# Sync-engine granule loop rescheduled with its block actions trailing the splits, and the squared-hidden work moved later on GpSimd and Vector

A Trainium2 kernel in raw Bass, reviewed for correctness before it was run.

## The reference

~~~python
import numpy as np
import jax
import jax.numpy as jnp
def _softmax(x, axis=-1):
    return jax.nn.softmax(x, axis=axis)
def _gelu(x):
    return jax.nn.gelu(x, approximate=True)
def _silu(x):
    return jax.nn.silu(x)
def _sigmoid(x):
    return jax.nn.sigmoid(x)
def _layernorm(x, axis=-1, eps=1e-05):
    m = jnp.mean(x, axis=axis, keepdims=True)
    v = jnp.var(x, axis=axis, keepdims=True)
    return (x - m) / jnp.sqrt(v + eps)
def _scatter_add(tgt, idx, src, axis=0):
    return tgt.at[idx].add(src)
def _segment_sum(src, seg, n):
    return jax.ops.segment_sum(src, seg, n)
kernel_name = 'mk_prb_d1_jaxref_r4_38bd3c'
def setup_inputs(seed: int=0):
    np.random.seed(seed)
    _w = jnp.asarray
    def _L0_attn_setup():
        import jax, jax.numpy as jnp
        import numpy as np
        K_FACTOR = 0.5
        key = jax.random.key(seed)
        k1, k2, k3, k4 = jax.random.split(key, 4)
        B, S, H, I = (1, 512, 1024, 2752)
        x = jax.random.normal(k1, (B, S, H), dtype=jnp.float32)
        w_gate = jax.random.normal(k2, (I, H), dtype=jnp.float32) * 0.02
        w_up = jax.random.normal(k3, (I, H), dtype=jnp.float32) * 0.02
        w_down = jax.random.normal(k4, (H, I), dtype=jnp.float32) * 0.02
        return {'x': x, 'w_gate': w_gate, 'w_up': w_up, 'w_down': w_down}
    _L0_attn_in = _L0_attn_setup()
    def _L0_ffn_setup():
        import jax, jax.numpy as jnp
        import numpy as np
        HID, INT, LAT, NE, K = (1024, 2048, 512, 8, 2)
        LN_EPS = 1e-05
        def _layernorm(x, gamma, beta):
            mu = jnp.mean(x, axis=-1, keepdims=True)
            var = jnp.var(x, axis=-1, keepdims=True)
            return (x - mu) * jax.lax.rsqrt(var + LN_EPS) * gamma + beta
        key = jax.random.key(seed)
        ks = jax.random.split(key, 8)
        s = lambda d: 1.0 / np.sqrt(d)
        return {'hidden_states': jax.random.normal(ks[0], (4, 512, HID), jnp.float32), 'gate_w': jax.random.normal(ks[1], (HID, NE), jnp.float32) * s(HID), 'up_w': jax.random.normal(ks[2], (HID, INT), jnp.float32) * s(HID), 'down_w': jax.random.normal(ks[3], (INT, HID), jnp.float32) * s(INT), 'fc1_w': jax.random.normal(ks[4], (HID, LAT), jnp.float32) * s(HID), 'fc2_w': jax.random.normal(ks[5], (LAT, HID), jnp.float32) * s(LAT), 'expert_w': jax.random.normal(ks[6], (LAT, LAT), jnp.float32), 'ln_gamma': jnp.ones((HID,), jnp.float32), 'ln_beta': jnp.zeros((HID,), jnp.float32)}
    _L0_ffn_in = _L0_ffn_setup()
    _d = {'L0_attn_x': _L0_attn_in['x'], 'L0_attn_w_gate': _L0_attn_in['w_gate'], 'L0_attn_w_up': _L0_attn_in['w_up'], 'L0_attn_w_down': _L0_attn_in['w_down'], 'L0_ffn_gate_w': _L0_ffn_in['gate_w'], 'L0_ffn_up_w': _L0_ffn_in['up_w'], 'L0_ffn_down_w': _L0_ffn_in['down_w'], 'L0_ffn_fc1_w': _L0_ffn_in['fc1_w'], 'L0_ffn_fc2_w': _L0_ffn_in['fc2_w'], 'L0_ffn_expert_w': _L0_ffn_in['expert_w'], 'L0_ffn_ln_gamma': _L0_ffn_in['ln_gamma'], 'L0_ffn_ln_beta': _L0_ffn_in['ln_beta']}
    _x0 = _d['L0_attn_x']
    _d['L0_attn_x'] = jax.random.normal(jax.random.fold_in(jax.random.key(seed), 1), (4, 512, 1024), dtype=_x0.dtype)
    del _x0
    return _d
def reference(L0_attn_x, L0_attn_w_gate, L0_attn_w_up, L0_attn_w_down, L0_ffn_gate_w, L0_ffn_up_w, L0_ffn_down_w, L0_ffn_fc1_w, L0_ffn_fc2_w, L0_ffn_expert_w, L0_ffn_ln_gamma, L0_ffn_ln_beta):
    def _L0_attn_ref(x, w_gate, w_up, w_down):
        import jax, jax.numpy as jnp
        import numpy as np
        K_FACTOR = 0.5
        s = jax.nn.silu(jnp.einsum('bsh,ih->bsi', x, w_gate))
        B, S, I = s.shape
        k = int(K_FACTOR * I)
        _, idx = jax.lax.top_k(-jnp.abs(s), k)
        flat = s.reshape(B * S, I)
        rows = jnp.arange(B * S)[:, None]
        flat = flat.at[rows, idx.reshape(B * S, k)].set(0.0)
        s = flat.reshape(B, S, I)
        s = s * jnp.einsum('bsh,ih->bsi', x, w_up)
        return jnp.einsum('bsi,hi->bsh', s, w_down)
    def _L0_ffn_ref(hidden_states, gate_w, up_w, down_w, fc1_w, fc2_w, expert_w, ln_gamma, ln_beta):
        import jax, jax.numpy as jnp
        import numpy as np
        HID, INT, LAT, NE, K = (1024, 2048, 512, 8, 2)
        LN_EPS = 1e-05
        def _layernorm(x, gamma, beta):
            mu = jnp.mean(x, axis=-1, keepdims=True)
            var = jnp.var(x, axis=-1, keepdims=True)
            return (x - mu) * jax.lax.rsqrt(var + LN_EPS) * gamma + beta
        logits = jnp.einsum('bsh,he->bse', hidden_states, gate_w)
        routing_weights, selected_experts = jax.lax.top_k(logits, K)
        h = jax.nn.relu(jnp.einsum('bsh,hi->bsi', hidden_states, up_w)) ** 2
        shared_out = jnp.einsum('bsi,ih->bsh', h, down_w)
        x_latent = jnp.einsum('bsh,hl->bsl', hidden_states, fc1_w)
        expert_out = jnp.einsum('bsl,lm->bsm', x_latent, expert_w)
        moe_out = expert_out * jnp.sum(routing_weights, axis=-1, keepdims=True)
        routed_out = jnp.einsum('bsl,lh->bsh', moe_out, fc2_w)
        return _layernorm(shared_out + routed_out, ln_gamma, ln_beta)
    x = L0_attn_x
    xn = _layernorm(x, axis=-1)
    x = x + _L0_attn_ref(xn, L0_attn_w_gate, L0_attn_w_up, L0_attn_w_down) + _L0_ffn_ref(xn, L0_ffn_gate_w, L0_ffn_up_w, L0_ffn_down_w, L0_ffn_fc1_w, L0_ffn_fc2_w, L0_ffn_expert_w, L0_ffn_ln_gamma, L0_ffn_ln_beta)
    return x
_drawn_inputs = setup_inputs
def setup_inputs(seed=0):
    import zlib
    import numpy as np
    out = dict(_drawn_inputs(seed))
    spreads = {'L0_ffn_ln_gamma': (1.0, 0.2), 'L0_ffn_ln_beta': (0.0, 0.1)}
    factors = {}
    for name, (base, spread) in spreads.items():
        noise = np.random.default_rng([zlib.crc32(name.encode()), seed]).standard_normal(out[name].shape)
        drawn = base * np.exp(spread * noise) if base else spread * noise
        out[name] = jnp.asarray(drawn.astype(out[name].dtype))
    for name, factor in factors.items():
        out[name] = (out[name] * factor).astype(out[name].dtype)
    return out
~~~

## The kernel before

This version passed the check below.

Parts that the change does not touch are left out, as marked.

~~~python
from contextlib import ExitStack
import numpy as np
import concourse.bass as bass
from concourse import mybir
F32 = mybir.dt.float32
F32R = mybir.dt.float32r
I32 = mybir.dt.int32
U8 = mybir.dt.uint8
BF16 = mybir.dt.bfloat16
I16 = mybir.dt.int16
ALU = mybir.AluOpType
ACT = mybir.ActivationFunctionType
AX = mybir.AxisListType
P = 128
N = 512
TOKENS, HID = 2048, 1024
GATED, SHARED, LATENT, EXPERTS = 2752, 2048, 512, 8
KEPT = GATED - GATED // 2
EPS = 1e-5
TILES = N // P
BLOCKS = TOKENS // N
HK = HID // P
LK = LATENT // P
GK = -(-GATED // P)
LAST = GATED - (GK - 1) * P
PAD = P - LAST
assert PAD == LAST
GC = -(-GATED // N)
TAIL = GATED - (GC - 1) * N
SC = SHARED // N
RING = 6
RAW = 4
LAG = 4
BITS = 31
STEPS = [(("gate", c), HK) for c in range(GC)]
STEPS += [(("latent", 0), HK), (("hidden", 0), HK), (("hidden", 1), HK),
          (("routed", 0), LK), (("routed", 1), LK), (("shared", 0), HK), (("shared", 1), HK),
          (("hidden", 2), HK), (("hidden", 3), HK), (("up", GC - 2), HK), (("shared", 2), HK), (("shared", 3), HK)]
STEPS += [(("up", c), HK) for c in range(GC - 2)]
STEPS += [(("out", 0), GK), (("out", 1), GK)]
GROUPS = [GC - 2, GC - 1, *range(GC - 2)]
CHUNKS = [c for g in GROUPS for c in range(4 * g, min(4 * g + 4, GK))]
START, END, SET = {}, {}, {}
# ... lines 44 to 47 left out
GRANULES = _m
ENDS = sorted(END.values())
INNER = GRANULES - len(STEPS)
TURN_AFTER = [5, 9, 13, 17]
AHEAD = 4
TURN_LEAD = 5
FILLED, USE = {}, {}
USES = [0] * 8
# ... lines 56 to 70 left out
for _t in range(TILES):
    for _h in range(2):
        _fill(("token", _t, _h), 2 * (_t % 2) + _h)
for _t in range(TILES):
    _fill(("out", 1, _t), 4 + _t)
FILLS = len(FILLED)
FIRST = [("token", 0), ("token", 1), ("weights", 0), ("token", 2), ("token", 3), ("weights", 1)]
FIRST_AT, _m = {}, 0
for _key in FIRST:
    FIRST_AT[_key] = _m
    _m += 2 if _key[0] == "token" else LK
FIRST_FILLS = _m
FIRST_USES = [2, 2, 2, 2, 2, 2, 2, 2]
def filled(b, key):
    left_out = 2 * TILES if b == BLOCKS - 1 and key[:2] == ("out", 1) else 0
    return FIRST_FILLS + b * FILLS + FILLED[key] + 1 - left_out
def emptied(b, key):
    bank, use = USE[key]
    return bank, 1 + FIRST_USES[bank] + b * USES[bank] + use + 1
def released(b, m):
    return b * INNER + sum(1 for x in range(m + 1) if x not in ENDS)
UP0, OUT0, OUT1 = START[("up", 0)], START[("out", 0)], START[("out", 1)]
HIGH_FROM = {"latent": 0, "hidden": LK, "turn": LK + SC * TILES, "token": LK + SC * TILES + GK}
HIGHS = LK + SC * TILES + GK + 2 * TILES
def highs(b, kind, n):
    return 2 * TILES + b * HIGHS + HIGH_FROM[kind] + n
READ_AT = {END[name] + LAG: name for name, _ in STEPS if name[0] in ("gate", "latent", "routed", "shared")}
READ_UP_AT = {END[("up", g)] + (2 if g == GROUPS[-1] else LAG): ("up", g) for g in range(GC - 1)}
NV = TILES // 2
NS = TILES - NV
VECTOR_TILES, SCALAR_TILES = range(NV), range(NV, TILES)
SEARCH_AT = {END[("gate", GC - 1)] + LAG + 1: 0}
while len(SEARCH_AT) < BITS:
    _last = max(SEARCH_AT)
    SEARCH_AT[_last + 3 + (len(SEARCH_AT) % 2 if len(SEARCH_AT) >= BITS // 2 else 0)] = len(SEARCH_AT)
SEARCH_FROM, SEARCH_END = min(SEARCH_AT), max(SEARCH_AT) + 3
MASK_AT = {max(SEARCH_END + 1 + i, END[("up", g)] + LAG + 1 if g < GC - 1 else 0): g
           for i, g in enumerate(GROUPS[:-1])}
MASK_AT[OUT0 + 3] = GROUPS[-1]
GATED_AT = {OUT0 - TURN_LEAD + c: c for c in range(GK)}
TURNED_AT = {OUT0 - TURN_LEAD + 3 + c: c for c in range(AHEAD)}
TURNED_AT.update({OUT0 + c: c for c in range(AHEAD, GK)})
assert len(GATED_AT) == GK and len(MASK_AT) == GC
READ_HIDDEN_AT = {END[("hidden", i)] + LAG: ("hidden", i) for i in range(SC)}
HIDDEN_AT = {END[("hidden", i)] + LAG + 1 + 2 * t: (i, t) for i in range(SC) for t in range(TILES)}
GPSIMD_HI = list(range(SEARCH_FROM, OUT0))
NORM_AT = [OUT0 + 6 + 3 * t for t in range(TILES)]
TOKENS_AT = [OUT0 + 20, OUT0 + 21, OUT1 + 10, OUT1 + 14]
RESIDUAL_LOAD = [UP0 + 2, UP0 + 3, NORM_AT[0] + 3, NORM_AT[1] + 3]
TOKENS_LOAD = [OUT0 + 14, OUT0 + 15, OUT1 + 7, OUT1 + 11]
def scalar_his(m):
    return sum(1 for x in range(m + 1) if x not in GPSIMD_HI)
def granule_read(eng, granule_used, bank_filled, b, m):
    if m in ENDS:
        name = next(s for s in END if END[s] == m)
        eng.wait_ge(bank_filled, filled(b, (*name, TILES - 1)))
    else:
        eng.wait_ge(granule_used, released(b, m))
def slot_loads(b, m):
    g = b * GRANULES + m
    return 16 * len(range(GRANULES + (g - GRANULES) % RING, g + 1, RING))
MAG_STEPS = (GC - 1) + 4
def searched(k):
    return 1 + k * (3 + NV)
SEARCHES = searched(BITS) + TILES + 4
def program(nc, x, w_gate, w_up, w_down, up_w, down_w, fc1_w, expert_w, fc2_w, gamma, beta, routed_w, y):
    ctx = ExitStack()
    with ctx:
        def sb(name, shape, dt):
            return ctx.enter_context(nc.sbuf_tensor(name, shape, dt))
        def over(name, shape, dt, offset):
            return nc.alloc_sbuf_tensor_at(name, shape, dt, offset=offset)
        def sem(name):
            return ctx.enter_context(nc.semaphore(name))
        split_w = nc.dram_tensor("split_w", (GRANULES, P, 2, N), F32, kind="Internal").ap()
        size = GK * TILES * P * 4
        acc_at = -(-nc.sbuf_base // 32) * 32
        a_at = acc_at + TILES * HID * 4
        u_at = a_at + size
        rows_at = u_at + size
        sb("regions", [P, (TILES * HID * 4 + 2 * size + 2 * HID * 4) // 4], F32)
        acc = over("acc", [P, TILES, HID], F32, acc_at)
# ... lines 153 to 164 left out
        tok = [sb(f"tok{i}", [P, HK, N], F32R) for i in range(2)]
        raw = sb("raw", [P, RAW, N], F32)
        w = sb("w", [P, RING, 2, N], F32R)
        positive = sb("positive", [P, GK, TILES, P], U8)
        gamma_all = sb("gamma_all", [P, HID], F32)
# ... lines 170 to 190 left out
        banks = [ctx.enter_context(nc.psum_tensor(f"bank{i}", [P, N], F32)) for i in range(8)]
        raw_loaded = [sem(f"raw_loaded{i}") for i in range(RAW)]
        split_stored = [sem(f"split_stored{i}") for i in range(RING)]
        split_loaded = [sem(f"split_loaded{i}") for i in range(RING)]
        rows_loaded = [sem(f"rows_loaded{i}") for i in range(2)]
        consts_loaded = sem("consts_loaded")
        ident_ready = sem("ident_ready")
        hi_ready = sem("hi_ready")
        lo_ready = sem("lo_ready")
        granule_used = sem("granule_used")
        bank_filled = sem("bank_filled")
        bank_emptied = [sem(f"bank_emptied{i}") for i in range(8)]
        operand_hi = sem("operand_hi")
# ... lines 204 to 222 left out
        std_ready = sem("std_ready")
        apply_step = sem("apply_step")
        tokens_ready = sem("tokens_ready")
        stored = sem("stored")
        def source(m):
            name = max((s for s in START if START[s] <= m), key=lambda s: START[s])
            (kind, i), k = name, m - START[name]
            if kind in ("gate", "up"):
                width = N if i < GC - 1 else TAIL + EXPERTS + TAIL
                src = w_gate if kind == "gate" else w_up
                return src[k * P:(k + 1) * P, i * N:i * N + width], width
            if kind == "latent":
                return fc1_w[k * P:(k + 1) * P, :], N
            if kind == "hidden":
                return up_w[k * P:(k + 1) * P, i * N:(i + 1) * N], N
            if kind == "routed":
                return routed_w[k * P:(k + 1) * P, i * N:(i + 1) * N], N
            if kind == "shared":
# ... lines 241 to 244 left out
        def split_slot_free(eng, m):
            eng.wait_ge(raw_loaded[m % RAW], 16 * (m // RAW + 1))
            if m >= RING:
                granule_read(eng, granule_used, bank_filled, 0, m - RING)
                eng.wait_ge(split_stored[m % RING], 16 * (m // RING))
        def rows_of(t):
            return rows[:, t % 2, :]
        block = ctx.enter_context(nc.Block())
        @block.sync
        def _(sp):
            def load_raw(m):
                src, width = source(m)
                if m == START[("routed", 0)]:
                    sp.wait_ge(routed_stored, 32)
                sp.dma_start(raw[:, m % RAW, 0:width], src).then_inc(raw_loaded[m % RAW], 16)
            def store_split(m):
                width = source(m)[1]
                sp.dma_start(split_w[m, :, :, 0:width],
                             w[:, m % RING, :, 0:width].bitcast(F32)).then_inc(split_stored[m % RING], 16)
            def load_split(g):
                m, r = g % GRANULES, g % RING
                width = source(m)[1]
                sp.dma_start(w[:, r, :, 0:width].bitcast(F32), split_w[m, :, :, 0:width]).then_inc(split_loaded[r], 16)
            def load_rows(b, t):
                sp.dma_start(rows_of(t), x[(b * TILES + t) * P:(b * TILES + t + 1) * P, :])\
                  .then_inc(rows_loaded[t % 2], 16)
            def store(b, i, t):
                s = slice(i * N, (i + 1) * N)
                bank, value = emptied(b, ("out", i, t))
                sp.wait_ge(bank_emptied[bank], value)
                sp.dma_start(y[(b * TILES + t) * P:(b * TILES + t + 1) * P, s], acc[:, t, s]).then_inc(stored, 16)
            for t in range(2):
                load_rows(0, t)
            for k in range(LK):
                sp.dma_start(expert_raw[:, k, :], expert_w[k * P:(k + 1) * P, :]).then_inc(first_loaded[k], 16)
                sp.dma_start(fc2_raw[:, k, :], fc2_w[k * P:(k + 1) * P, :]).then_inc(first_loaded[k], 16)
            for t in range(2, TILES):
                sp.wait_ge(bank_filled, FIRST_AT[("token", t - 2)] + 2)
                load_rows(0, t)
            for m in range(RAW):
                load_raw(m)
            sp.dma_start(gamma_all[:, :], gamma.to_broadcast([P, HID])).then_inc(consts_loaded, 16)
            sp.dma_start(beta_all[:, :], beta.to_broadcast([P, HID])).then_inc(consts_loaded, 16)
            for h in range(2):
                s = slice(h * N, (h + 1) * N)
                for t in range(LK):
                    sp.wait_ge(bank_emptied[4 + t], 2 + h)
                sp.dma_start(routed_w[:, s].rearrange("(k p) n -> p k n", p=P), acc[:, :, s]).then_inc(routed_stored, 16)
            for b in range(BLOCKS):
                for m in range(GRANULES):
                    if b == 0:
                        sp.wait_ge(lo_ready, m + 1)
                        if m + RAW < GRANULES:
                            load_raw(m + RAW)
                        store_split(m)
                    if b * GRANULES + m + RING in range(GRANULES, BLOCKS * GRANULES):
                        granule_read(sp, granule_used, bank_filled, b, m)
                        if b == 0:
                            sp.wait_ge(split_stored[m % RING], 16 * (m // RING + 1))
                        load_split(b * GRANULES + m + RING)
                    for t in range(TILES):
                        if m == RESIDUAL_LOAD[t]:
                            if t < 2:
                                sp.wait_ge(bank_filled, filled(b, ("routed", 1, TILES - 1)))
                            else:
                                sp.wait_ge(apply_step, b * 4 * TILES + 4 * (t - 1))
                            load_rows(b, t)
                        if m == OUT1 + LAG + 2 + t:
                            store(b, 0, t)
                        if m == TOKENS_LOAD[t] and b + 1 < BLOCKS:
                            if t < 2:
                                sp.wait_ge(apply_step, b * 4 * TILES + 4 * (t + 3))
                            else:
                                sp.wait_ge(bank_filled, filled(b, ("token", t - 2, 1)))
                            load_rows(b + 1, t)
                for t in range(TILES):
                    store(b, 1, t)
            sp.wait_ge(stored, 16 * (2 * TILES * BLOCKS + 1))
        @block.gpsimd
        def _(pool):
            pool.memset(ident[:, :], 0.0).then_inc(ident_ready, 1)
            pool.wait_ge(ident_ready, 1)
            pool.affine_select(out=ident[:, :], in_=ident[:, :], compare_op=ALU.not_equal, fill=1.0,
                               base=0, pattern=[[-1, P]], channel_multiplier=1).then_inc(ident_ready, 1)
            for h in range(2):
                for k in range(LK):
                    if h == 0:
                        pool.wait_ge(first_hi, 2 * k + 1)
                        pool.tensor_tensor(expert[1][:, k, :], expert_raw[:, k, :], expert[0][:, k, :],
                                           ALU.subtract).then_inc(first_lo, 1)
                        pool.wait_ge(first_hi, 2 * k + 2)
                    s = slice(h * N, (h + 1) * N)
                    pool.tensor_tensor(fc2[1][:, k, s], fc2_raw[:, k, s], fc2[0][:, k, s],
                                       ALU.subtract).then_inc(first_lo, 1)
            for b in range(BLOCKS):
                for m in range(GRANULES):
                    width = source(m)[1]
                    r = m % RING
                    words, hi, lo = raw[:, m % RAW, 0:width], w[:, r, 0, 0:width], w[:, r, 1, 0:width]
                    if b == 0:
                        if m in GPSIMD_HI:
                            split_slot_free(pool, m)
                            pool.tensor_scalar(hi, words, 1.0, 1.0, ALU.mult, ALU.mult).then_inc(gpsimd_hi, 1)
                            pool.wait_ge(gpsimd_hi, GPSIMD_HI.index(m) + 1)
                        else:
                            pool.wait_ge(hi_ready, scalar_his(m))
                        pool.tensor_tensor(lo, words, hi, ALU.subtract).then_inc(lo_ready, 1)
                    if m in HIDDEN_AT:
                        i, t = HIDDEN_AT[m]
                        pool.wait_ge(operand_hi, highs(b, "hidden", i * TILES + t + 1))
                        n = i % 2 * TILES + t
                        pool.tensor_tensor(squares[:, n, :], squares[:, n, :], squares[:, n, :],
                                           ALU.mult).then_inc(squared, 1)
                    if m in GATED_AT:
                        c = CHUNKS[GATED_AT[m]]
                        pool.wait_ge(masked, (b * GC + GROUPS.index(c // 4) + 1) * TILES)
                        if c == GK - 1:
                            pool.tensor_tensor(prod[:, c, :, LAST:P], prod[:, c, :, 0:LAST], mag[:, c, :, 0:LAST],
                                               ALU.mult).then_inc(doubled, 1)
                            pool.wait_ge(doubled, b + 1)
                        units = slice(0, P if c < GK - 1 else LAST)
                        pool.tensor_tensor(prod[:, c, :, units], prod[:, c, :, units], mag[:, c, :, units],
                                           ALU.mult).then_inc(prod_ready, 1)
        @block.scalar
        def _(act):
            def split(m):
                width = source(m)[1]
                r = m % RING
                split_slot_free(act, m)
                act.activation(w[:, r, 0, 0:width], raw[:, m % RAW, 0:width], ACT.Copy).then_inc(hi_ready, 1)
            def standard(e, t):
                act.wait_ge(norm_step, 5 * e + 5)
                act.activation(std[:, t:t + 1], var[:, t:t + 1], ACT.Sqrt).then_inc(std_ready, 1)
            def count(b, k, n, t):
                act.wait_ge(search, b * SEARCHES + searched(k) + 1)
                if k or n:
                    act.wait_ge(counted, (b * BITS + k) * NS + n)
                act.activation(junk_s[:, :, :], mag[:, :, t, :], ACT.Sign, scale=-1.0,
                               bias=cand[:, t:t + 1], accum_out=cnt[:, t:t + 1]).then_inc(counted, 1)
            def turn_tokens(t, fills):
                for h in range(2):
                    act.wait_ge(bank_filled, fills[h])
                    half = HK // 2
                    act.activation(tok[0][:, h * half:(h + 1) * half, t * P:(t + 1) * P],
                                   banks[2 * (t % 2) + h][:, :].rearrange("p (k n) -> p k n", n=P),
                                   ACT.Copy).then_inc(operand_hi, 1)
            def read_step(b, name):
                kind, i = name
                if kind == "routed" and i == 0:
                    act.wait_ge(stored, 16 * (b * 2 * TILES + 1))
                    act.wait_ge(route_ready, (b + 1) * (TILES + 1))
                for t in range(TILES):
                    bank = USE[(*name, t)][0]
                    if kind == "gate":
                        act.wait_ge(bank_filled, filled(b, (*name, t)))
                        if i < GC - 1:
                            act.activation(mag[:, 4 * i:4 * i + 4, t, :],
                                           banks[bank][:, :].rearrange("p (k n) -> p k n", n=P),
                                           ACT.Silu).then_inc(bank_emptied[bank], 1)
                        else:
                            act.activation(mag[:, GK - 2, t, :], banks[bank][:, 0:P], ACT.Silu).then_inc(silu_done, 1)
                            act.activation(mag[:, GK - 1, t, 0:LAST], banks[bank][:, P:P + LAST],
                                           ACT.Silu).then_inc(silu_done, 1)
                    if kind == "latent":
                        act.wait_ge(bank_filled, filled(b, (*name, t)))
                        act.activation(latent[0][:, t, :], banks[bank][:, :], ACT.Copy).then_inc(operand_hi, 1)
                    if kind == "hidden":
                        act.wait_ge(bank_filled, filled(b, (*name, t)))
                        act.activation(squares[:, i % 2 * TILES + t, :], banks[bank][:, :],
                                       ACT.Relu).then_inc(bank_emptied[bank], 1)
                    if kind == "routed":
                        act.wait_ge(bank_filled, filled(b, (*name, t)))
                        act.activation(acc[:, t, i * N:(i + 1) * N], banks[bank][:, :], ACT.Copy,
                                       scale=route[:, t:t + 1]).then_inc(bank_emptied[bank], 1)
# ... lines 419 to 428 left out
            def first_tokens(t):
                turn_tokens(t, [FIRST_AT[("token", t)] + 1, FIRST_AT[("token", t)] + 2])
            standard(0, 0)
            standard(1, 1)
# ... lines 433 to 441 left out
            first_tokens(3)
            for b in range(BLOCKS):
                for m in range(GRANULES):
                    if b == 0 and m not in GPSIMD_HI:
                        split(m)
                    for at in (READ_AT, READ_HIDDEN_AT):
                        if m in at:
                            read_step(b, at[m])
                    if m in HIDDEN_AT:
                        square_hidden(b, *HIDDEN_AT[m])
                    for n, t in enumerate(SCALAR_TILES):
                        if m - n in SEARCH_AT:
                            count(b, SEARCH_AT[m - n], n, t)
                    for t in range(TILES):
                        if m == NORM_AT[t]:
                            standard(TILES + 8 * b + t, t)
                        if m == TOKENS_AT[t] and b + 1 < BLOCKS:
                            standard(TILES + 8 * b + TILES + t, t)
                        if m == OUT1 + TURN_AFTER[t] + LAG and b + 1 < BLOCKS:
                            turn_tokens(t, [filled(b, ("token", t, h)) for h in range(2)])
                    if m in TURNED_AT:
                        i = TURNED_AT[m]
                        c, bank = CHUNKS[i], USE[("turn", 0, i)][0]
                        act.wait_ge(bank_filled, filled(b, ("turn", 0, i)))
                        act.activation(prod_t[0][:, c, :], banks[bank][:, :], ACT.Copy).then_inc(operand_hi, 1)
        @block.tensor
        def _(pe):
# ... lines 469 to 475 left out
            def turn_token(t):
                for h in range(2):
                    for k in range(HK // 2):
                        last = pe.transpose(banks[2 * (t % 2) + h][:, k * P:(k + 1) * P],
                                            rows_of(t)[:, (h * HK // 2 + k) * P:(h * HK // 2 + k + 1) * P], ident[:, :])
                    last.then_inc(bank_filled, 1)
            def turn_product(b, i):
                c, bank = CHUNKS[i], USE[("turn", 0, i)][0]
                wait_bank(b, ("turn", 0, i))
                pe.wait_ge(prod_ready, b * GK + i + 1)
                for t in range(TILES):
                    last = pe.transpose(banks[bank][:, t * P:(t + 1) * P], prod[:, c, t, :], ident[:, :])
                last.then_inc(bank_filled, 1)
            def granule(b, name, k, count):
                kind, i = name
                m = START[name] + k
                width = source(m)[1]
                r = (b * GRANULES + m) % RING
                if b == 0:
                    pe.wait_ge(lo_ready, m + 1)
                else:
                    pe.wait_ge(split_loaded[r], slot_loads(b, m))
                if kind == "gate" and i == 0 and k == 0:
                    for t in range(TILES):
                        pe.wait_ge(bank_emptied[t], 1 + FIRST_USES[t] + b * USES[t])
                if kind == "routed" and i == 0:
                    bank, value = emptied(b, ("latent", 0, k))
                    pe.wait_ge(bank_emptied[bank], value)
                if kind == "shared":
                    pe.wait_ge(hidden_lo, b * SC * TILES + HK * (i // 2) + k + 2)
                if kind == "out" and i == 0:
                    bank, value = emptied(b, ("turn", 0, k))
                    pe.wait_ge(bank_emptied[bank], value)
                right = [w[:, r, part, 0:width] for part in range(2)]
                for t in range(TILES):
# ... lines 511 to 516 left out
                    elif kind in ("latent", "hidden"):
                        last = product(out[:, :], [w[:, r, part, s] for part in range(2)], [p[:, k, :] for p in tok],
                                       k == 0, k == count - 1)
                    else:
                        left = {"routed": latent, "shared": hidden, "out": prod_t}[kind]
                        c = CHUNKS[k] if kind == "out" else k
                        if kind == "out" and c == GK - 1:
                            assert 0 < k < count - 1
                            pe.matmul(out[:, :], left[0][:, c, s], right[0], start=False, stop=False)
                            last = pe.matmul(out[:, :], left[0][:, c, s], right[1], start=False, stop=False)
                        else:
                            last = product(out[:, :], [p[:, c, s] for p in left], right, k == 0, k == count - 1)
                    if k == count - 1:
                        last.then_inc(bank_filled, 1)
                if k < count - 1:
                    last.then_inc(granule_used, 1)
            for s in bank_emptied:
                pe.sem_inc(s, 1)
            pe.wait_ge(ident_ready, 2)
            for kind, i in FIRST:
                if kind == "token":
                    pe.wait_ge(tokens_ready, i + 1)
                    if i >= 2:
                        for h in range(2):
                            pe.wait_ge(bank_emptied[2 * (i % 2) + h], 2)
                    turn_token(i)
                else:
                    for k in range(LK):
                        pe.wait_ge(first_lo, 2 * LK + k + 1 if i else 2 * k + 2)
                        for t in range(LK):
                            if k == 0 and i:
                                pe.wait_ge(bank_emptied[4 + t], 2)
                            last = product(banks[4 + t][:, :], [p[:, k, t * P:(t + 1) * P] for p in expert],
                                           [p[:, k, i * N:(i + 1) * N] for p in fc2], k == 0, k == LK - 1)
                            if k == LK - 1:
                                last.then_inc(bank_filled, 1)
            for b in range(BLOCKS):
                for name, count in STEPS:
                    for k in range(count):
# ... lines 556 to 560 left out
                        if name == ("out", 1) and k in TURN_AFTER and b + 1 < BLOCKS:
                            t = TURN_AFTER.index(k)
                            pe.wait_ge(tokens_ready, TILES * (b + 1) + t + 1)
                            for h in range(2):
                                wait_bank(b, ("token", t, h))
                            turn_token(t)
        @block.vector
        def _(dve):
# ... lines 569 to 595 left out
            def read_gate(b, c):
                if c < GC - 1:
# ... lines 598 to 600 left out
                    parts = [(slice(4 * c, 4 * c + 4), slice(0, P))]
                else:
                    dve.wait_ge(silu_done, (b + 1) * 2 * TILES)
                    parts = [(GK - 2, slice(0, P)), (GK - 1, slice(0, LAST))]
# ... lines 605 to 616 left out
            def read_step(b, name):
                kind, i = name
                if kind == "gate":
                    read_gate(b, i)
                    if i == GC - 1:
# ... lines 622 to 624 left out
                        for t in range(TILES):
                            bank = USE[("gate", GC - 1, t)][0]
                            for ks, ns, first in ((GK - 2, slice(0, P), TAIL + EXPERTS),
                                                  (GK - 1, slice(0, LAST), TAIL + EXPERTS + P)):
                                ins = dve.scalar_tensor_tensor(
                                    out=prod[:, ks, t, ns], in0=positive[:, ks, t, ns], scalar=-1.0,
                                    in1=banks[bank][:, first:first + ns.stop], op0=ALU.add, op1=ALU.mult)
                                ins.then_inc(bank_emptied[bank] if ks == GK - 1 else kept, 1)
                for t in range(TILES):
                    key = (*name, t)
# ... lines 635 to 640 left out
                    if kind == "shared":
                        dve.wait_ge(bank_filled, filled(b, key))
                        over_bank, over_value = emptied(b, ("routed" if i < 2 else "shared", i % 2, t))
                        dve.wait_ge(bank_emptied[over_bank], over_value)
                        dve.tensor_tensor(acc[:, t, cols], banks[bank][:, :], acc[:, t, cols],
                                          ALU.add).then_inc(bank_emptied[bank], 1)
                    if kind == "up":
                        dve.wait_ge(bank_filled, filled(b, key))
                        dve.scalar_tensor_tensor(out=prod[:, 4 * i:4 * i + 4, t, :],
                                                 in0=positive[:, 4 * i:4 * i + 4, t, :], scalar=-1.0,
# ... lines 651 to 715 left out
            def mask(b, g):
                ks = slice(4 * g, min(4 * g + 4, GK))
                for t in range(TILES):
                    bank, value = emptied(b, ("up", g, t) if g < GC - 1 else ("gate", g, t))
                    dve.wait_ge(bank_emptied[bank], value)
                    if g == GC - 1:
# ... lines 722 to 725 left out
            def add_out(b, i):
                for t in range(TILES):
                    bank = USE[("out", i, t)][0]
                    dve.wait_ge(bank_filled, filled(b, ("out", i, t)))
                    dve.wait_ge(apply_step, (b * TILES + t + 1) * 4)
                    dve.tensor_tensor(acc[:, t, i * N:(i + 1) * N], banks[bank][:, :], acc[:, t, i * N:(i + 1) * N],
                                      ALU.add).then_inc(bank_emptied[bank], 1)
            def apply_norm(b, t):
                at = (b * TILES + t) * 4
                dve.tensor_scalar(acc[:, t, :], acc[:, t, :], mv[:, t, 0:1], rstd[:, t:t + 1], ALU.subtract,
                                  ALU.mult).then_inc(apply_step, 1)
                dve.wait_ge(apply_step, at + 1)
                dve.tensor_tensor(acc[:, t, :], acc[:, t, :], gamma_all[:, :], ALU.mult).then_inc(apply_step, 1)
            def apply_rest(b, t):
                at = (b * TILES + t) * 4
                dve.wait_ge(apply_step, at + 2)
                dve.tensor_tensor(acc[:, t, :], acc[:, t, :], beta_all[:, :], ALU.add).then_inc(apply_step, 1)
                dve.wait_ge(apply_step, at + 3)
                dve.wait_ge(rows_loaded[t % 2], 16 * (2 + 4 * b + t // 2 + 1))
                dve.tensor_tensor(acc[:, t, :], acc[:, t, :], rows_of(t), ALU.add).then_inc(apply_step, 1)
            def first_copy(h):
                for t in range(LK):
                    dve.wait_ge(bank_filled, FIRST_AT[("weights", h)] + t + 1)
                    dve.tensor_copy(acc[:, t, h * N:(h + 1) * N], banks[4 + t][:, :]).then_inc(bank_emptied[4 + t], 1)
            dve.sem_inc(norm_step, 1)
            dve.sem_inc(hidden_lo, 1)
            dve.memset(most[:, :], 0.0).then_inc(constants_set, 1)
            dve.wait_ge(constants_set, 1)
            normalise(0, 0, 1)
            normalise(1, 1, 1)
            turn_tokens(0, 0)
            turn_tokens(1, 2)
            normalise(2, 2, 2)
            normalise(3, 3, 2)
            first_copy(0)
            turn_tokens(2, 4)
            turn_tokens(3, 6)
            first_copy(1)
            dve.wait_ge(consts_loaded, 32)
            for b in range(BLOCKS):
                for m in range(GRANULES):
                    if m in READ_AT:
                        read_step(b, READ_AT[m])
                    if m - 1 in HIDDEN_AT:
                        i, t = HIDDEN_AT[m - 1]
                        n = i % 2 * TILES + t
                        dve.wait_ge(squared, b * SC * TILES + i * TILES + t + 1)
                        dve.tensor_tensor(hidden[1][:, n, :], squares[:, n, :], hidden[0][:, n, :],
                                          ALU.subtract).then_inc(hidden_lo, 1)
                    if m in READ_UP_AT:
                        read_step(b, READ_UP_AT[m])
                    if m == SEARCH_FROM:
                        dve.wait_ge(mag_ready, (b + 1) * MAG_STEPS)
                        dve.memset(thr[:, :], 0.0).then_inc(search, 1)
                    if m in SEARCH_AT:
                        if SEARCH_AT[m]:
                            settle(b, SEARCH_AT[m] - 1)
                        search_bit(b, SEARCH_AT[m])
                    if m == SEARCH_END:
                        settle(b, BITS - 1)
                        drop_ties(b)
                    if m in MASK_AT:
                        mask(b, MASK_AT[m])
                    for t in range(TILES):
                        if m == NORM_AT[t]:
                            for i in (2, 3):
                                bank, value = emptied(b, ("shared", i, t))
                                dve.wait_ge(bank_emptied[bank], value)
                            moments(TILES + 8 * b + t, t, acc[:, t, :])
                        if m == NORM_AT[t] + 1:
                            inverse(TILES + 8 * b + t, t)
                            apply_norm(b, t)
                        if m == NORM_AT[t] + 2:
                            apply_rest(b, t)
                        if m == TOKENS_AT[t] and b + 1 < BLOCKS:
                            normalise(TILES + 8 * b + TILES + t, t, 2 + 4 * b + 2 + t // 2 + 1)
                        if m == OUT1 + TURN_AFTER[t] + LAG and b + 1 < BLOCKS:
                            turn_tokens(t, highs(b, "token", 2 * t))
                    if m in TURNED_AT:
                        i = TURNED_AT[m]
                        c, bank = CHUNKS[i], USE[("turn", 0, i)][0]
                        lo, n = (prod_t[1], slice(0, P)) if c < GK - 1 else (prod_t[0], slice(LAST, P))
                        dve.wait_ge(operand_hi, highs(b, "turn", i + 1))
                        dve.tensor_tensor(lo[n, c, :], banks[bank][n, :], prod_t[0][n, c, :],
                                          ALU.subtract).then_inc(bank_emptied[bank], 1)
                    if m == OUT1 + LAG:
                        add_out(b, 0)
                add_out(b, 1)
def kernel(**inputs):
# ... lines 815 to 828 left out
    args = [nc.dram_tensor(f"{k}_dram", v.shape, F32, kind="ExternalInput").ap() for k, v in arrays.items()]
    y = nc.dram_tensor("y_dram", (TOKENS, HID), F32, kind="ExternalOutput").ap()
    routed_w = nc.dram_tensor("routed_w", (LATENT, HID), F32, kind="Internal").ap()
# ... lines 832 to 835 left out
~~~

## The change

The sync queue's nested loops over blocks and granules become one running index. Raw loads and split stores for granule `g` are issued promptly, while ring reloads, row loads and output stores are handled `BEHIND = RING - 1` granules later. At the end of block 0, waits for ring slots then no longer hold up the remaining split stores. GpSimd squares the hidden tiles `SQUARE_LAG = 2` granules later, and Vector forms the low part one granule after that, so neither stalls on ScalarE's square.

~~~diff
--- before.py
+++ after.py
@@ -112,8 +112,10 @@
 TURNED_AT.update({OUT0 + c: c for c in range(AHEAD, GK)})
 assert len(GATED_AT) == GK and len(MASK_AT) == GC
 READ_HIDDEN_AT = {END[("hidden", i)] + LAG: ("hidden", i) for i in range(SC)}
 HIDDEN_AT = {END[("hidden", i)] + LAG + 1 + 2 * t: (i, t) for i in range(SC) for t in range(TILES)}
+SQUARE_LAG = 2
+BEHIND = RING - 1
 GPSIMD_HI = list(range(SEARCH_FROM, OUT0))
 NORM_AT = [OUT0 + 6 + 3 * t for t in range(TILES)]
 TOKENS_AT = [OUT0 + 20, OUT0 + 21, OUT1 + 10, OUT1 + 14]
 RESIDUAL_LOAD = [UP0 + 2, UP0 + 3, NORM_AT[0] + 3, NORM_AT[1] + 3]
@@ -289,37 +291,40 @@
                 s = slice(h * N, (h + 1) * N)
                 for t in range(LK):
                     sp.wait_ge(bank_emptied[4 + t], 2 + h)
                 sp.dma_start(routed_w[:, s].rearrange("(k p) n -> p k n", p=P), acc[:, :, s]).then_inc(routed_stored, 16)
-            for b in range(BLOCKS):
-                for m in range(GRANULES):
+            for g in range(BLOCKS * GRANULES + BEHIND):
+                if g < GRANULES:
+                    sp.wait_ge(lo_ready, g + 1)
+                    if g + RAW < GRANULES:
+                        load_raw(g + RAW)
+                    store_split(g)
+                if g < BEHIND:
+                    continue
+                b, m = divmod(g - BEHIND, GRANULES)
+                if g - BEHIND + RING in range(GRANULES, BLOCKS * GRANULES):
+                    granule_read(sp, granule_used, bank_filled, b, m)
                     if b == 0:
-                        sp.wait_ge(lo_ready, m + 1)
-                        if m + RAW < GRANULES:
-                            load_raw(m + RAW)
-                        store_split(m)
-                    if b * GRANULES + m + RING in range(GRANULES, BLOCKS * GRANULES):
-                        granule_read(sp, granule_used, bank_filled, b, m)
-                        if b == 0:
-                            sp.wait_ge(split_stored[m % RING], 16 * (m // RING + 1))
-                        load_split(b * GRANULES + m + RING)
+                        sp.wait_ge(split_stored[m % RING], 16 * (m // RING + 1))
+                    load_split(g - BEHIND + RING)
+                for t in range(TILES):
+                    if m == RESIDUAL_LOAD[t]:
+                        if t < 2:
+                            sp.wait_ge(bank_filled, filled(b, ("routed", 1, TILES - 1)))
+                        else:
+                            sp.wait_ge(apply_step, b * 4 * TILES + 4 * (t - 1))
+                        load_rows(b, t)
+                    if m == OUT1 + LAG + 2 + t:
+                        store(b, 0, t)
+                    if m == TOKENS_LOAD[t] and b + 1 < BLOCKS:
+                        if t < 2:
+                            sp.wait_ge(apply_step, b * 4 * TILES + 4 * (t + 3))
+                        else:
+                            sp.wait_ge(bank_filled, filled(b, ("token", t - 2, 1)))
+                        load_rows(b + 1, t)
+                if m == GRANULES - 1:
                     for t in range(TILES):
-                        if m == RESIDUAL_LOAD[t]:
-                            if t < 2:
-                                sp.wait_ge(bank_filled, filled(b, ("routed", 1, TILES - 1)))
-                            else:
-                                sp.wait_ge(apply_step, b * 4 * TILES + 4 * (t - 1))
-                            load_rows(b, t)
-                        if m == OUT1 + LAG + 2 + t:
-                            store(b, 0, t)
-                        if m == TOKENS_LOAD[t] and b + 1 < BLOCKS:
-                            if t < 2:
-                                sp.wait_ge(apply_step, b * 4 * TILES + 4 * (t + 3))
-                            else:
-                                sp.wait_ge(bank_filled, filled(b, ("token", t - 2, 1)))
-                            load_rows(b + 1, t)
-                for t in range(TILES):
-                    store(b, 1, t)
+                        store(b, 1, t)
             sp.wait_ge(stored, 16 * (2 * TILES * BLOCKS + 1))
         @block.gpsimd
         def _(pool):
             pool.memset(ident[:, :], 0.0).then_inc(ident_ready, 1)
@@ -348,10 +353,10 @@
                             pool.wait_ge(gpsimd_hi, GPSIMD_HI.index(m) + 1)
                         else:
                             pool.wait_ge(hi_ready, scalar_his(m))
                         pool.tensor_tensor(lo, words, hi, ALU.subtract).then_inc(lo_ready, 1)
-                    if m in HIDDEN_AT:
-                        i, t = HIDDEN_AT[m]
+                    if m - SQUARE_LAG in HIDDEN_AT:
+                        i, t = HIDDEN_AT[m - SQUARE_LAG]
                         pool.wait_ge(operand_hi, highs(b, "hidden", i * TILES + t + 1))
                         n = i % 2 * TILES + t
                         pool.tensor_tensor(squares[:, n, :], squares[:, n, :], squares[:, n, :],
                                            ALU.mult).then_inc(squared, 1)
@@ -765,10 +770,10 @@
             for b in range(BLOCKS):
                 for m in range(GRANULES):
                     if m in READ_AT:
                         read_step(b, READ_AT[m])
-                    if m - 1 in HIDDEN_AT:
-                        i, t = HIDDEN_AT[m - 1]
+                    if m - SQUARE_LAG - 1 in HIDDEN_AT:
+                        i, t = HIDDEN_AT[m - SQUARE_LAG - 1]
                         n = i % 2 * TILES + t
                         dve.wait_ge(squared, b * SC * TILES + i * TILES + t + 1)
                         dve.tensor_tensor(hidden[1][:, n, :], squares[:, n, :], hidden[0][:, n, :],
                                           ALU.subtract).then_inc(hidden_lo, 1)
~~~

## The check

The check is the build for the chip, then a run in the instruction-level simulator with its race detector on. The run must end, and the outputs must be finite and agree with the reference within bounds. The ways it can end:

A. it passes
B. a data race: two accesses to the same memory (SBUF, PSUM or DRAM) that nothing orders, a PSUM bank conflict among them
C. a semaphore race: a wait that different increments can meet, or an increment or clear that is not ordered with a wait and can change what the wait sees
D. deadlock or hang: instructions wait on each other for ever, whether the build finds the cycle, the simulator stops, or the run times out
E. NaN or inf turns up in an output or on the way
F. wrong values: finite, but they differ from the reference by more than the check allows
G. a read of memory that was never written or still holds another tile's data, or an access out of bounds
H. the build refuses the kernel: no space, an operand or instruction that the hardware rules do not allow, or a check of the builder such as low-precision accumulation
I. the chip stops the program with an error

## The review, before the run

Numbers used: GK=22, and the steps sum to GRANULES=212 with START of shared 0 = 80, OUT0=168 and OUT1=190. `GPSIMD_HI` is 52..167, so from 168 on ScalarE makes the high part with `split(m)` in block 0.

**Split ring at the block turn.** At g=211 sync stores split 211, then waits for granule 206 and for `split_stored[2]`, and issues `load_split(212)`. Slot 212%6 = 206%6 = 2, and the indices agree with `slot_loads`. Slot overwrite is ordered by `granule_read` plus `split_stored`. Raw slots are ordered by `lo_ready`. Safe.

**Squared hidden tiles.** GpSimd now works at 70..76, 78..84, 110..116 and 118..124, and Vector one granule later. Counts of `squared` and `hidden_lo` are unchanged. Shared 0 at k=7 (granule 87) needs Vector at 85, which needs GpSimd at 84, which needs PE to have read granule 78. There is no cycle. Reuse of `squares[:, n, :]` by hidden i+2 is ordered through `hidden_lo`, then PE, then `bank_filled`. Safe.

**Row loads in block 0.** This is the doubtful place. The actions for `m` now run at g = m+5, and for g < 212 sync first executes `sp.wait_ge(lo_ready, g + 1)`. Each row load therefore now needs five more granules split than before. Each must be compared with its consumer.

- Residual t=2: m=177, g=182. It needs `split(182)`, which needs PE at 176, which needs Vector at 176. Vector consumes the rows at 182. Closed.
- Residual t=3: m=180, g=185. It needs PE at 179. Vector consumes the rows at 185. Closed.
- Next tokens t=0: m=182, g=187. It needs `split(187)`. ScalarE's `standard` for it is at 188. Closed.
- Next tokens t=1: m=183, g=188. It needs `split(188)`, which ScalarE issues before `standard` at 189. Closed, with nothing to spare.
- Next tokens t=2: `TOKENS_LOAD[2]` = OUT1+7 = 197, so g=202, and sync needs `lo_ready` ≥ 203. `TOKENS_AT[2]` = OUT1+10 = 200.

The last case does not close:

1. ScalarE at m=200 runs `split(200)` and then `standard(TILES + 8 * b + TILES + t, t)`. That call waits on `norm_step` ≥ 5·10+5 = 55, the end of Vector's moments for event 10.
2. Vector's `normalise(10, 2, 6)` at m=200 needs the sixth load of row slot 0. Two initial loads, two residual loads and the next block's t=0 make five. The sixth is exactly this token load.
3. That load is issued only at sync g=202, and sync is already held at g=201 by `lo_ready` ≥ 202.
4. `lo_ready` 202 needs GpSimd's low part of granule 201. That waits on `hi_ready` at `scalar_his(201)`, which is ScalarE's `split(201)`.
5. ScalarE runs its program in order and is still in m=200.

The circle is ScalarE → Vector → sync → GpSimd → ScalarE. Before the change the load ran at `lo_ready` ≥ 198, which ScalarE had already passed. The schedule had three granules of slack and the change takes five. Token t=3 (load at 201, so g=206, used at 204) has the same shape.

No other path issues that load: b=0 satisfies `b + 1 < BLOCKS`, and 201 and 202 are both below GRANULES. The wait inside `normalise` is in the left-out lines, but its third argument is the row-load count and its moments read those rows. Blocks 1 to 3 have no `lo_ready` wait and would be fine.

**Other items.** `store(b, 1, t)` at m=211 keeps its place, and total `stored` counts are the same. Arithmetic, shapes and dtypes are untouched. No new unordered access precedes the stall.

Least trusted place: `b, m = divmod(g - BEHIND, GRANULES)`, with the row loads placed after the `lo_ready` wait.

Chances: A 4%, B 2%, C 1%, D 91%, E 0.5%, F 0.5%, G 0.5%, H 0.3%, I 0.2%.

Forecast: D

## The result

The version deadlocked.

~~~text
DeadlockException: Deadlock detected!
simulate(): machine quiescent with 53 timeline(s) still parked — deadlock:
  core 0 I-18777: parked on SemWait { wait: SyncWait { sync_type: semaphore, id: 116, ant_name: Some("rows_loaded0"), wait_mode: sem_ge_imm, wait_value: Some(96), wait_reg: None }, receive_overhead_ns: 11 }
  core 0 I-3103: parked on SemWait { wait: SyncWait { sync_type: semaphore, id: 120, ant_name: Some("hi_ready"), wait_mode: sem_ge_imm, wait_value: Some(86), wait_reg: None }, receive_overhead_ns: 35 }
  core 0 I-3105: parked on DeviceAcquire { device: Engine { engine: Pool, component: WAIT_STAGE }, role: OTHER, parts: DeviceParts { mask: 65535, mode: 0 } }
  core 0 I-3107: parked on DeviceAcquire { device: Engine { engine: Pool, component: WAIT_STAGE }, role: OTHER, parts: DeviceParts { mask: 65535, mode: 0 } }
  core 0 I-3109: parked on DeviceAcquire { device: Engine { engine: Pool, component: WAIT_STAGE }, role: OTHER, parts: DeviceParts { mask: 65535, mode: 0 } }
  core 0 I-3111: parked on DeviceAcquire { device: Engine { engine: Pool, component: WAIT_STAGE }, role: OTHER, parts: DeviceParts { mask: 65535, mode: 0 } }
  core 0 I-3113: parked on DeviceAcquire { device: Engine { engine: Pool, component: WAIT_STAGE }, role: OTHER, parts: DeviceParts { mask: 65535, mode: 0 } }
  core 0 I-3115: parked on DeviceAcquire { device: Engine { engine: Pool, component: WAIT_STAGE }, role: OTHER, parts: DeviceParts { mask: 65535, mode: 0 } }
  core 0 I-3117: parked on DeviceAcquire { device: Engine { engine: Pool, component: WAIT_STAGE }, role: OTHER, parts: DeviceParts { mask: 65535, mode: 0 } }
  core 0 I-3119: parked on DeviceAcquire { device: Engine { engine: Pool, component: WAIT_STAGE }, role: OTHER, parts: DeviceParts { mask: 65535, mode: 0 } }
  core 0 I-3127: parked on DeviceAcquire { device: Engine { engine: Pool, component: ISSUE_QUEUE }, role: OTHER, parts: DeviceParts { mask: 65535, mode: 0 } }
  core 0 I-4113: parked on SemWait { wait: SyncWait { sync_type: semaphore, id: 154, ant_name: Some("norm_step"), wait_mode: sem_ge_imm, wait_value: Some(55), wait_reg: None }, receive_overhead_ns: 8 }
  core 0 I-4116: parked on DeviceAcquire { device: Engine { engine: Activation, component: WAIT_STAGE }, role: OTHER, parts: DeviceParts { mask: 65535, mode: 0 } }
  core 0 I-716: parked on SemWait { wait: SyncWait { sync_type: semaphore, id: 121, ant_name: Some("lo_ready"), wait_mode: sem_ge_imm, wait_value: Some(202), wait_reg: None }, receive_overhead_ns: 0 }
  core 0 I-843
~~~

## The repair

A later version passed the same check. Against the failing version:

~~~diff
--- before.py
+++ after.py
@@ -292,44 +292,44 @@
                 for t in range(LK):
                     sp.wait_ge(bank_emptied[4 + t], 2 + h)
                 sp.dma_start(routed_w[:, s].rearrange("(k p) n -> p k n", p=P), acc[:, :, s]).then_inc(routed_stored, 16)
             for g in range(BLOCKS * GRANULES + BEHIND):
                 if g < GRANULES:
                     sp.wait_ge(lo_ready, g + 1)
                     if g + RAW < GRANULES:
                         load_raw(g + RAW)
                     store_split(g)
-                if g < BEHIND:
-                    continue
-                b, m = divmod(g - BEHIND, GRANULES)
-                if g - BEHIND + RING in range(GRANULES, BLOCKS * GRANULES):
+                if g >= BEHIND and g - BEHIND + RING in range(GRANULES, BLOCKS * GRANULES):
+                    b, m = divmod(g - BEHIND, GRANULES)
                     granule_read(sp, granule_used, bank_filled, b, m)
                     if b == 0:
                         sp.wait_ge(split_stored[m % RING], 16 * (m // RING + 1))
                     load_split(g - BEHIND + RING)
-                for t in range(TILES):
-                    if m == RESIDUAL_LOAD[t]:
-                        if t < 2:
-                            sp.wait_ge(bank_filled, filled(b, ("routed", 1, TILES - 1)))
-                        else:
-                            sp.wait_ge(apply_step, b * 4 * TILES + 4 * (t - 1))
-                        load_rows(b, t)
-                    if m == OUT1 + LAG + 2 + t:
-                        store(b, 0, t)
-                    if m == TOKENS_LOAD[t] and b + 1 < BLOCKS:
-                        if t < 2:
-                            sp.wait_ge(apply_step, b * 4 * TILES + 4 * (t + 3))
-                        else:
-                            sp.wait_ge(bank_filled, filled(b, ("token", t - 2, 1)))
-                        load_rows(b + 1, t)
-                if m == GRANULES - 1:
+                if g - BEHIND in range(GRANULES - 1, BLOCKS * GRANULES, GRANULES):
                     for t in range(TILES):
-                        store(b, 1, t)
+                        store((g - BEHIND) // GRANULES, 1, t)
+                if g not in range(GRANULES, GRANULES + BEHIND):
+                    b, m = divmod(g if g < GRANULES else g - BEHIND, GRANULES)
+                    for t in range(TILES):
+                        if m == RESIDUAL_LOAD[t]:
+                            if t < 2:
+                                sp.wait_ge(bank_filled, filled(b, ("routed", 1, TILES - 1)))
+                            else:
+                                sp.wait_ge(apply_step, b * 4 * TILES + 4 * (t - 1))
+                            load_rows(b, t)
+                        if m == OUT1 + LAG + 2 + t:
+                            store(b, 0, t)
+                        if m == TOKENS_LOAD[t] and b + 1 < BLOCKS:
+                            if t < 2:
+                                sp.wait_ge(apply_step, b * 4 * TILES + 4 * (t + 3))
+                            else:
+                                sp.wait_ge(bank_filled, filled(b, ("token", t - 2, 1)))
+                            load_rows(b + 1, t)
             sp.wait_ge(stored, 16 * (2 * TILES * BLOCKS + 1))
         @block.gpsimd
         def _(pool):
             pool.memset(ident[:, :], 0.0).then_inc(ident_ready, 1)
             pool.wait_ge(ident_ready, 1)
             pool.affine_select(out=ident[:, :], in_=ident[:, :], compare_op=ALU.not_equal, fill=1.0,
                                base=0, pattern=[[-1, P]], channel_multiplier=1).then_inc(ident_ready, 1)
             for h in range(2):
                 for k in range(LK):
~~~

## Which parts matter

Each of these was run through the same check:

- only the part of the repair at lines 301 to 304 (from `if g < BEHIND:`) of the failing version: deadlocked, as before
- only the part of the repair at lines 309 to 326 (from `for t in range(TILES):`) of the failing version: passed the check

## Why

The fault is where sync's row loads sit in its new loop. For `g < GRANULES`, sync first runs `sp.wait_ge(lo_ready, g + 1)`. Only then, with `b, m = divmod(g - BEHIND, GRANULES)`, does it run the actions of granule m = g − 5. In block 0 every row load therefore needs five more split granules than before.

The load that breaks is `load_rows(1, 2)`. `TOKENS_LOAD[2]` is OUT1 + 7 = 197, so it is issued at g = 202. `TOKENS_AT[2]` is OUT1 + 10 = 200, so Vector and ScalarE consume it at m = 200.

Each engine's place in its own code order is as follows.

1. Vector, at m = 200, is in `normalise` for event 4 + 4 + 2 = 10. It needs the sixth load of row slot 0: two first loads, two residual loads, the next block's t = 0, then this one. 16·6 = 96 is the printed `rows_loaded0` wait.
2. ScalarE, at m = 200, has done `split(200)` and is in `standard`, waiting on 5·10 + 5 = 55. That is the printed `norm_step` wait. Its `split(201)` comes later in its program.
3. GpSimd is at granule 201, waiting for `scalar_his(201)` = 202 − 116 = 86. That is the printed `hi_ready` wait. ScalarE has supplied 52 + 33 = 85.
4. Sync is at g = 201, waiting for `lo_ready` ≥ 202. The load at g = 202 comes after this wait.

So Vector waits for sync, sync for GpSimd, GpSimd for ScalarE and ScalarE for Vector. In the version that passed, the load came after `lo_ready` ≥ 198, for which ScalarE need go no further than `split(197)`. Since `split(200)` precedes `standard`, three granules of delay fit and five do not.

The cure is the repair of lines 309 to 326, which alone passed the check. It recomputes `b, m = divmod(g if g < GRANULES else g - BEHIND, GRANULES)`, so block 0's row loads and first-half stores run at g = m again. The t = 2 load is then issued at g = 197. The t = 3 load runs at g = 201 instead of 206 and is used at 204. This removes the circle rather than hiding it. Ring reloads and `store(b, 1, t)` still trail by five granules.

The range excluded from the row actions, g = 212 to 216, would only replay m = 207 to 211, where no row action is due.

The repair of lines 301 to 304 is not needed. Alone it deadlocked, but by reading it also leaves `m` at 3, from the `load_raw` loop, until g = 211, so block 0's row loads up to then are never issued. Its message is not shown, so that run shows only that the part does not cure.

`SQUARE_LAG` has nothing to do with the fault: the repair leaves it in place and passed.

Two points stay open. The printed list is cut off. `lo_ready` ≥ 202 is also PE's wait at granule 201, and the message names no engine for I-716; its number, below GpSimd's I-3103, fits sync, whose block is written first. By the code, sync must be held at that wait too, or the load would go out.

## On a chip

It would hang on a chip too, because the four waits form a cycle in the programs themselves and no timing can break it. The Trainium skill's page "Debugging Trainium Hangs" lists an unsatisfiable set of semaphore waits as a cause of hangs that end in an execution timeout; no run on a chip is shown.

## The review in hindsight

The review was right in cause and letter. The deciding step was to compare the new trip of each moved row load with the trip of its consumer: "`TOKENS_LOAD[2]` = OUT1+7 = 197, so g=202 … `TOKENS_AT[2]` = OUT1+10 = 200". It then walked the four engines round the circle. Its values (55, the sixth load of slot 0, `lo_ready` ≥ 202) are those of the printed message. Its reading of the left-out `normalise` wait as a row-load count is confirmed by `rows_loaded0` at 96.

One small slip does not affect the result. For next tokens t=1 it says "Closed, with nothing to spare". ScalarE issues `split(189)` before `standard` at m = 189, by the same rule that gave three granules of slack at m = 200. The load at g = 188 therefore has one granule in hand on that chain.

## What to carry to other kernels

When a queue's actions are moved later relative to a wait at the head of the same loop, compare every moved action with its consumer: check whether the consumer's trip minus the action's old trip covers the added delay. Here loads with five or six granules of distance survived a delay of five, and the first load with three did not. Follow the head wait back through every engine that feeds it, because an engine that must get past the moved action before it can feed the wait closes a cycle. Delay only the actions that need it: moving the row loads back while the ring reloads stayed behind passed the check.
